# A change to a kernel

A Trainium2 kernel in raw Bass. Each change is traced through the code before it is run; then its result is given, and at the end why.

## The inputs

From the reference program:

~~~python
kernel_name = 'mk_xattn_ffn_d1_seqx_r8_4f8848'
~~~

The reference program's inputs, by name, type and shape:

~~~text
x: float32 [4, 256, 256]
ctx_1024: float32 [4, 256, 128]
L0_xattn_in_proj_w: float32 [256, 128]
L0_xattn_conv_w: float32 [256, 4]
L0_xattn_conv_b: float32 [256]
L0_xattn_x_proj_w: float32 [40, 256]
L0_xattn_dt_proj_w: float32 [256, 8]
L0_xattn_dt_proj_b: float32 [256]
L0_xattn_A_log: float32 [256, 16]
L0_xattn_D: float32 [256]
L0_ffn_sw1: float32 [2, 256, 176]
L0_ffn_sb1: float32 [2, 176]
L0_ffn_sw2: float32 [2, 176, 256]
L0_ffn_sb2: float32 [2, 256]
L0_ffn_rw1: float32 [32, 256, 176]
L0_ffn_rb1: float32 [32, 176]
L0_ffn_rw2: float32 [32, 176, 256]
L0_ffn_rb2: float32 [32, 256]
L0_ffn_router_w: float32 [256, 32]
L0_ffn_router_b: float32 [32]
~~~

## The kernel

This version passes the check below. Parts that the changes do not touch are left out, as marked.

~~~python
from contextlib import ExitStack
import concourse.bass as bass
from concourse import mybir
F32 = mybir.dt.float32
F32R = mybir.dt.float32r
BF16 = mybir.dt.bfloat16
ALU = mybir.AluOpType
ACT = mybir.ActivationFunctionType
AX = mybir.AxisListType
P = 128
B, L, DX = 4, 256, 256
DC_IN = 128
KD = DX // P
NS, DR, KC = 16, 8, 4
NR, NSH, HID, TOPK = 32, 2, 176, 6
NT_S = -(-NSH * HID // P)
NT_R = NR * HID // P
NT = NT_S + NT_R
PAIRS = [[0, 1], [2]] + [[t, t + 1] for t in range(NT_S, NT, 2)]
NP = len(PAIRS)
NPR = NT_R // 2
NC = NS // 2
EPS = 1e-5
LOWEST = -3.0e38
HUGE = 3.0e38
WCH = 4
NW = -(-NT // WCH)
PAR = {}
# ... lines 29 to 33 left out
NPAR = _at
CHUNKS = [(("chunk", c), 5 + (c * 14) // 8) for c in range(NC)]
FRONT = [("xin", 0), ("cv0", 0), ("stats", 0), ("taps", 0), ("rs1", 1), ("econv", 1), ("nb1", 1), ("uclip", 1),
         ("usig", 2), ("u", 2), ("xdbl", 3), ("split0", 3), ("split", 3), ("zsig", 3), ("zmul", 4), ("dt", 4), ("sp", 4),
         ("delta", 4)]
BACK = [("x1", 19), ("mean", 20), ("centre", 20), ("var", 21), ("r2", 21), ("norm", 21), ("xh", 22), ("logits", 22),
        ("xl", 22), ("top", 22), ("ex", 23), ("gates", 23)]
STEPS = FRONT + CHUNKS + BACK
PROLOGUE = ["xin", "cv0", "stats", "rs1", "taps", "econv", "nb1", "uclip", "usig", "u", "xdbl", "zsig", "split0", "zmul",
            "dt", "split", "sp", "delta"] + [n for n, _ in CHUNKS + BACK]
assert sorted(map(str, PROLOGUE)) == sorted(str(n) for n, _ in STEPS)
TURN_AT = 1
SKEW = 3
RING = 4
BIG = 2.0 ** 63
def xattn_ffn_kernel(nc: bass.Bass, xT_d, xr_d, ctx_d, par_d, small_d, w1_d, w2_d, selg_d, selbc_d, out_d):
    ctx = ExitStack()
    with ctx:
        def sb(name, shape, dt=F32):
            return ctx.enter_context(nc.sbuf_tensor(name, shape, dt))
        def ps(name, shape, dt=F32):
            return ctx.enter_context(nc.psum_tensor(name, shape, dt))
        def sem(name):
            return ctx.enter_context(nc.semaphore(name))
        xT = sb("xT", [P, KD, L])
        xr = sb("xr", [P, KD, DX])
        ctxT = sb("ctxT", [P, B, L])
        par = sb("par", [P, NPAR])
        small = sb("small", [NR + NSH, 2 * DX])
        w1h = sb("w1h", [P, NT, KD * P], F32R)
        w1l = sb("w1l", [P, NT, KD * P], F32R)
        w2 = sb("w2", [P, RING, 2, DX])
        w2l = sb("w2l", [P, RING, 2, DX], F32R)
        w2h = sb("w2h", [P, RING, 2, DX], F32R)
        selg = sb("selg", [3 * NR, NT_R, P], BF16)
        selbc = sb("selbc", [3 * 2 * NS, 2 * NS], BF16)
        def pv(name):
            return par[:, PAR[name][0]:PAR[name][1]]
        win, cb, dtb, dd, rb, b1, ident = (pv(n) for n in ("win", "cb", "dtb", "dd", "rb", "b1", "ident"))
        xbc = pv("xbc").rearrange("p (k m) -> p k m", k=KD)
        xdt = pv("xdt").rearrange("p (k m) -> p k m", k=KD)
        cw = pv("cw").rearrange("p (k m) -> p k m", k=KD)
        rw = pv("rw").rearrange("p (k m) -> p k m", k=KD)
# ... lines 77 to 82 left out
        st6 = sb("st6", [P, KD, 6])
        mv = sb("mv", [P, KD, 2])
        rs1 = sb("rs1", [P, KD])
# ... lines 86 to 93 left out
        sz = sb("sz", [P, KD, L])
# ... lines 95 to 98 left out
        x1 = sb("x1", [P, 2, KD, L])
# ... lines 100 to 123 left out
        hg = stage[:].rearrange("p h (a b l) -> p (h a) b l", a=2, b=2)
        hh = sb("hh", [P, 4, 2, L], F32R)
        hl = sb("hl", [P, 4, 2, L], F32R)
        z = [ps(f"z{i}", [P, 2, L]) for i in range(2)]
        gb = [ps(f"gb{i}", [P, 2, L]) for i in range(2)]
        acc = ps("acc", [P, KD, L])
# ... lines 130 to 133 left out
        ld_ctx, ld_par, ld_xr, ld_xT, ld_sel, ld_selg = (sem(n) for n in
                                                         ("ld_ctx", "ld_par", "ld_xr", "ld_xT", "ld_sel", "ld_selg"))
        ld_w1 = [sem(f"ld_w1_{i}") for i in range(2)]
        ld_w2 = [sem(f"ld_w2_{i}") for i in range(RING)]
        w1h_done, w1l_done = sem("w1h_done"), sem("w1l_done")
        dve_step, dve_router_step, act_step = sem("dve_step"), sem("dve_router_step"), sem("act_step")
        aexp_done, aneg_done, const_done = sem("aexp_done"), sem("aneg_done"), sem("const_done")
        names = ["xin_done", "conv_done", "econv_done", "u_done", "dtlo_done", "xdbl_done", "dtl_done", "bcs_done", "dt_done",
                 "v_done", "sp_done", "delta_done", "zz_done", "ez_done", "b_ready", "c_ready", "bu_done", "da_ready",
                 "scan_done", "prod_done", "y_folded", "x1_done", "xs_done", "mean_done", "sq_done", "var_done", "r2_done",
                 "xh_done", "xl_done", "logits_done", "nm_done", "ex_done", "g3_done", "turned", "gates_done",
                 "z_ready", "relu_done", "hg_done", "acc_done", "ot_done", "stored", "aggr_done", "rs1_done", "nb1_done",
                 "cv0_done", "bc0_done", "y_added", "uclip_done", "usig_done", "gb_ready", "hh_done", "hl_done", "w2h_done", "w2l_done"]
        S = {n: sem(n) for n in names}
        block = ctx.enter_context(nc.Block())
        class Steps:
            def __init__(self, eng, s, per):
                self.eng, self.s, self.n, self.per, self.base = eng, s, per, per, 0
            def start(self, b):
                assert self.n == self.per, self.n
                self.n, self.base = 0, b * self.per
            def did(self, ins):
                ins.then_inc(self.s, 1)
                self.n += 1
            def wait(self):
                self.eng.wait_ge(self.s, self.base + self.n)
            def then(self, ins):
                self.did(ins)
                self.wait()
        def run(eng, ffn_pair, ffn_end, step):
            for name in PROLOGUE:
                step(name, 0)
            with eng.Fori(0, B - 1) as i:
                for p in range(NP):
                    ffn_pair(i, p, True)
                ffn_end(i)
            for p in range(NP):
                ffn_pair(B - 1, p, False)
            ffn_end(B - 1)
        def nothing(*_):
            pass
        def beside(p, step, b):
            for name, at in STEPS:
                if at == p:
                    step(name, b)
        def first(name, b):
            return type(b) is int and b == 0
        @block.sync
        def _(eng):
            eng.dma_start(par[:], par_d).then_inc(ld_par, 16)
            eng.dma_start(ctxT[:], ctx_d).then_inc(ld_ctx, 16)
            eng.dma_start(small[:], small_d).then_inc(ld_par, 16)
            eng.dma_start(xr[:], xr_d[:, :, 0, :]).then_inc(ld_xr, 16)
            eng.dma_start(selbc[:], selbc_d).then_inc(ld_sel, 16)
            eng.dma_start(xT[:], xT_d[:, :, 0, :]).then_inc(ld_xT, 16)
            for i in range(NW):
                a, e = i * WCH, min(NT, (i + 1) * WCH)
                if i >= 2:
                    eng.wait_ge(w1l_done, i - 1)
                eng.dma_start(stage[:, i % 2, 0:(e - a) * KD * P].rearrange("p (t m) -> p t m", m=KD * P),
                              w1_d[:, a:e, :]).then_inc(ld_w1[i % 2], 16)
            eng.dma_start(selg[:], selg_d).then_inc(ld_selg, 16)
            def load_w2(p):
                t, n = PAIRS[p][0], len(PAIRS[p])
                eng.dma_start(w2[:, p % RING, 0:n, :], w2_d[:, t:t + n, :]).then_inc(ld_w2[p % RING], 16)
            for p in range(RING):
                load_w2(p)
            def store(b):
                eng.wait_ge(S["ot_done"], b + 2)
                eng.dma_start(out_d[:, :, b, :], x1[:, b % 2]).then_inc(S["stored"], 16)
            with eng.Fori(0, B - 1) as i:
                eng.wait_ge(S["zz_done"], i + 1)
                eng.dma_start(xr[:], xr_d[:, :, i + 1, :]).then_inc(ld_xr, 16)
                eng.wait_ge(S["x1_done"], i + 1)
                eng.dma_start(xT[:], xT_d[:, :, i + 1, :]).then_inc(ld_xT, 16)
                for p in range(NP):
                    eng.wait_ge(S["w2l_done"], i * NP + p + 1)
                    load_w2((p + RING) % NP)
                store(i)
            for p in range(NP - RING):
                eng.wait_ge(S["w2l_done"], (B - 1) * NP + p + 1)
                load_w2(p + RING)
            store(B - 1)
            eng.wait_ge(S["stored"], 16 * (B + 1))
        @block.tensor
        def _(pe):
            def sum_states(c):
                for k in range(KD):
                    for j in range(2):
                        if k + j == 0:
                            pe.wait_ge(S["prod_done"], c + 1)
                        mm = pe.matmul(acc[:, k, :], ident, (pr, ya)[c % 2][:, k, j * L:(j + 1) * L],
                                       start=c + k + j == 0, stop=c == NC - 1 and j == 1, skip_group_check=True)
                mm.then_inc(S["y_added"], 1)
            def step(name, b):
                if name == "xin":
                    if type(b) is int:
                        pe.wait_ge(ld_par, 32)
                        pe.wait_ge(ld_ctx, 16)
                    for k in range(KD):
                        mm = pe.matmul(bb[:, k, :], win[:, k * P:(k + 1) * P], ctxT[:, b, :], start=True, stop=True)
                    mm.then_inc(S["xin_done"], 1)
                elif name == "xdbl":
                    pe.wait_ge(S["u_done"], b + 1)
                    for k in range(KD):
                        mm = pe.matmul(cc[0:DR, 0, :], xdt[:, k, :], u[:, k, :], start=k == 0, stop=k == KD - 1)
                    mm.then_inc(S["dtlo_done"], 1)
                    for k in range(KD):
                        mm = pe.matmul(misc[0:96, 0, :], xbc[:, k, :], u[:, k, :], start=k == 0, stop=k == KD - 1)
                    mm.then_inc(S["xdbl_done"], 1)
                elif name == "dt":
                    pe.wait_ge(S["dtl_done"], b + 1)
                    for k in range(KD):
                        mm = pe.matmul(bb[:, k, :], dtw[:, k * P:(k + 1) * P], dtl, start=True, stop=True)
                    mm.then_inc(S["dt_done"], 1)
                elif type(name) is tuple:
                    c = name[1]
# ... lines 251 to 263 left out
                    for j in range(2):
                        n = NS + 2 * c + j
                        mm = pe.matmul(cc[:, j, :], selbc[:, n:n + 1].broadcast_to([96, P]), bcs[:],
                                       start=True, stop=True)
                    mm.then_inc(S["c_ready"], 1)
                    if first(name, b):
                        if c:
# ... lines 271 to 273 left out
                elif name == "mean":
                    if type(b) is int:
                        pe.wait_ge(const_done, 3)
                    pe.wait_ge(S["x1_done"], b + 1)
                    for k in range(KD):
                        mm = pe.matmul(misc[:, 0, :], meanw[:], x1[:, b % 2, k, :], start=k == 0, stop=k == KD - 1)
                    mm.then_inc(S["mean_done"], 1)
                elif name == "var":
                    pe.wait_ge(S["sq_done"], b + 1)
                    for k in range(KD):
                        mm = pe.matmul(misc[:, 0, :], meanw[:], sq[:, k, :], start=k == 0, stop=k == KD - 1)
                    mm.then_inc(S["var_done"], 1)
                elif name == "logits":
                    pe.wait_ge(S["xs_done"], b + 1)
                    for t in range(2):
                        for k in range(KD):
                            mm = pe.matmul(misc[:, t, 0:NR], xs[:, k, t * P:(t + 1) * P], rw[:, k, :],
                                           start=k == 0, stop=k == KD - 1)
                    mm.then_inc(S["logits_done"], 1)
            def turn(b):
                pe.wait_ge(S["g3_done"], b + 1)
                for t in range(2):
                    pe.transpose(miscb[0:3 * NR, t * P:(t + 1) * P], g3[:, t].rearrange("p a b -> p (a b)"), identb[:])
                for t in range(2):
                    mm = pe.transpose(misc[0:NR + NSH, 1, t * P:(t + 1) * P], g34[:, t, :], ident)
                mm.then_inc(S["turned"], 1)
            def second_layer(b, p):
                pe.wait_ge(S["hl_done"], b * NP + p + 1)
                pe.wait_ge(S["w2l_done"], b * NP + p + 1)
                if p == 0:
                    pe.wait_ge(S["ot_done"], b + 1)
                for i, t in enumerate(PAIRS[p]):
                    lo, hi = w2l[:, p % RING, i, :], w2h[:, p % RING, i, :]
                    hh_, hl_ = hh[:, p % 4, i, :], hl[:, p % 4, i, :]
                    for k in range(KD):
                        one = slice(k * P, (k + 1) * P)
                        pe.matmul(acc[:, k, :], lo[:, one], hh_, start=t + k == 0, stop=False, skip_group_check=True)
                        pe.matmul(acc[:, k, :], hi[:, one], hl_, start=False, stop=False, skip_group_check=True)
                        pe.matmul(acc[:, k, :], hi[:, one], hh_, start=False, stop=False, skip_group_check=True)
                if p == NP - 1:
                    for k in range(KD):
                        mm = pe.matmul(acc[:, k, :], b2x[:, k * P:(k + 1) * P], gT[:], start=False, stop=True,
                                       skip_group_check=True)
                    mm.then_inc(S["acc_done"], 1)
            def pair(b, p, more):
                if p == 0:
                    pe.wait_ge(S["xl_done"], b + 1)
                if p >= 2:
                    pe.wait_ge(S["hg_done"], b * NP + p - 1)
                for i, t in enumerate(PAIRS[p]):
                    if t % WCH == 0:
                        pe.wait_ge(w1l_done, t // WCH + 1)
                    for k in range(KD):
                        one = slice(k * P, (k + 1) * P)
                        xh_, xl_ = xh[:, b % 2, k, :], xl[:, b % 2, k, :]
                        pe.matmul(z[p % 2][:, i, :], w1l[:, t, one], xh_, start=k == 0, stop=False)
                        pe.matmul(z[p % 2][:, i, :], w1h[:, t, one], xl_, start=False, stop=False)
                        mm = pe.matmul(z[p % 2][:, i, :], w1h[:, t, one], xh_, start=False, stop=k == KD - 1)
                mm.then_inc(S["z_ready"], 1)
                if PAIRS[p][0] >= NT_S:
                    if p == TURN_AT + 1:
                        pe.wait_ge(ld_selg, 16)
                        pe.wait_ge(S["gates_done"], b + 1)
                    for i, t in enumerate(PAIRS[p]):
                        mm = pe.matmul(gb[p % 2][:, i, :], selg[:, t - NT_S, :], gst[:], start=True, stop=True)
                    mm.then_inc(S["gb_ready"], 1)
                if p == TURN_AT:
                    turn(b)
                if more:
                    beside(p, step, b + 1)
                if p >= SKEW:
                    second_layer(b, p - SKEW)
            def end(b):
                for p in range(NP - SKEW, NP):
                    second_layer(b, p)
            run(pe, pair, end, step)
        @block.scalar
        def _(act):
# ... lines 352 to 356 left out
            def split_w1(n):
                for i in todo[:n]:
                    a, e = i * WCH, min(NT, (i + 1) * WCH)
                    act.wait_ge(ld_w1[i % 2], 16 * (i // 2 + 1))
                    act.activation(w1h[:, a:e, :].rearrange("p t m -> p (t m)"), stage[:, i % 2, 0:(e - a) * KD * P],
                                   ACT.Copy).then_inc(w1h_done, 1)
                del todo[:n]
            def step(name, b):
                if name == "xin":
                    me.start(b)
                elif name == "rs1":
                    act.wait_ge(S["aggr_done"], b + 1)
                    me.then(act.activation(rs1[:], mv[:, :, 1], ACT.Ln, bias=epsc[:]))
                    act.activation(rs1[:], rs1[:], ACT.Exp, scale=-0.5).then_inc(S["rs1_done"], 1)
                elif name == "cv0":
                    act.wait_ge(S["xin_done"], b + 1)
                    for k in range(KD):
                        ins = act.activation(cv[:, k, :], bb[:, k, :], ACT.Identity, scale=cw[:, k, KC - 1:KC],
                                             bias=cb[:, k:k + 1])
                    ins.then_inc(S["cv0_done"], 1)
                elif name == "econv":
                    act.wait_ge(S["conv_done"], b + 1)
                    act.activation(e1[:], cv[:], ACT.Exp, scale=-1.0).then_inc(S["econv_done"], 1)
                elif name == "usig":
                    act.wait_ge(S["uclip_done"], b + 1)
                    me.then(act.activation(e1[:], e1[:], ACT.Ln))
                    act.activation(e1[:], e1[:], ACT.Exp, scale=-1.0).then_inc(S["usig_done"], 1)
                    if first(name, b):
                        split_w1(1)
                elif name == "zsig":
                    act.wait_ge(S["nb1_done"], b + 1)
                    for k in range(KD):
                        ins = act.activation(sz[:, k, :], xr[:, k, :], ACT.Identity, scale=rs1[:, k:k + 1],
                                             bias=nb1[:, k:k + 1])
                    ins.then_inc(S["zz_done"], 1)
                    act.wait_ge(S["zz_done"], b + 1)
                    me.then(act.activation(ez[:], sz[:], ACT.Exp, scale=-1.0))
                    me.then(act.activation(ez[:], ez[:], ACT.Ln, bias=1.0))
                    act.activation(ez[:], ez[:], ACT.Exp, scale=-1.0).then_inc(S["ez_done"], 1)
                elif name == "split0":
                    act.wait_ge(S["dtlo_done"], b + 1)
                    act.activation(dtl, cc[0:DR, 0, :], ACT.Copy).then_inc(S["dtl_done"], 1)
                    act.wait_ge(S["xdbl_done"], b + 1)
                    act.activation(bcs[:], misc[0:96, 0, :], ACT.Copy).then_inc(S["bc0_done"], 1)
                    if first(name, b):
                        split_w1(1)
                elif name == "sp":
# ... lines 404 to 409 left out
                    for k in range(KD):
                        act.activation(v[:, k, :], bb[:, k, :], ACT.Relu, bias=dtb[:, k:k + 1])
                    me.wait()
                    act.activation(sp[:], sp[:], ACT.Ln, bias=1.0).then_inc(S["sp_done"], 1)
                    if first(name, b):
                        split_w1(1)
                elif type(name) is tuple:
# ... lines 417 to 421 left out
                    for k in range(KD):
                        if c:
                            act.wait_ge(S["scan_done"], (b * NC + c - 1) * KD + k + 1)
                        for j in range(2):
                            n = k * NS + 2 * c + j
                            ins = act.activation(dA[:, k, j * L:(j + 1) * L], delta[:, k, :], ACT.Exp,
                                                 scale=aneg[:, n:n + 1])
                        ins.then_inc(S["da_ready"], 1)
                    if first(name, b):
                        split_w1(1)
# ... lines 432 to 434 left out
                elif name == "r2":
                    act.wait_ge(S["var_done"], b + 1)
                    me.then(act.activation(r2, misc[:, 0, :], ACT.Ln, bias=epsc[:]))
                    act.activation(r2, r2, ACT.Exp, scale=-0.5).then_inc(S["r2_done"], 1)
                elif name == "xh":
                    act.wait_ge(S["xs_done"], b + 1)
                    act.activation(xh[:, b % 2], xs[:], ACT.Copy).then_inc(S["xh_done"], 1)
                elif name == "ex":
                    act.wait_ge(S["nm_done"], b + 1)
                    for t in range(2):
                        ins = act.activation(ex[:, t, :], lg[:, t, 0:NR], ACT.Exp, bias=nm[:, t:t + 1])
                    ins.then_inc(S["ex_done"], 1)
            def pair(b, p, more):
                if first("pair", b) or p == 0:
                    act.wait_ge(w1l_done, NW)
                act.wait_ge(S["z_ready"], b * NP + p + 1)
                for i, t in enumerate(PAIRS[p]):
                    ins = act.activation(hg[:, p % 4, i, :], z[p % 2][:, i, :], ACT.Relu, bias=b1[:, t:t + 1])
                ins.then_inc(S["relu_done"], 1)
                if p:
                    upper_h(b, p - 1)
                n = len(PAIRS[p])
                act.wait_ge(ld_w2[p % RING], b * (16 * NP // RING) + 16 * (p // RING + 1))
                act.activation(w2h[:, p % RING, 0:n, :], w2[:, p % RING, 0:n, :], ACT.Copy).then_inc(S["w2h_done"], 1)
                if p == TURN_AT:
                    act.wait_ge(S["turned"], b + 1)
                    act.activation(gst[:], miscb[0:3 * NR, 0:L], ACT.Copy)
                    act.activation(gT[:], misc[0:NR + NSH, 1, :], ACT.Copy).then_inc(S["gates_done"], 1)
                if more:
                    beside(p, step, b + 1)
            def upper_h(b, p):
                n = len(PAIRS[p])
                act.wait_ge(S["hg_done"], b * NP + p + 1)
                act.activation(hh[:, p % 4, 0:n], hg[:, p % 4, 0:n], ACT.Copy).then_inc(S["hh_done"], 1)
            run(act, pair, lambda b: upper_h(b, NP - 1), step)
        @block.vector
        def _(dve):
            me, own = Steps(dve, dve_step, 18), Steps(dve, dve_router_step, 15)
            dve.memset(epsc[:], EPS).then_inc(const_done, 1)
            dve.memset(meanw[:], 1.0 / DX).then_inc(const_done, 1)
            dve.memset(lg[:], LOWEST).then_inc(S["ot_done"], 1)
            dve.memset(g34[:], 1.0 / NSH).then_inc(S["stored"], 16)
            dve.wait_ge(ld_par, 32)
            dve.tensor_copy(identb[:], ident).then_inc(const_done, 1)
            dve.wait_ge(aexp_done, 1)
            dve.tensor_scalar(aneg[:], aneg[:], -1.0, None, ALU.mult).then_inc(aneg_done, 1)
            def step(name, b):
                if name == "xin":
                    me.start(b)
                elif name == "taps":
                    dve.wait_ge(S["xin_done"], b + 1)
                    dve.wait_ge(S["cv0_done"], b + 1)
                    for s in range(1, KC):
                        if s > 1:
                            me.wait()
                        for k in range(KD):
                            ins = dve.scalar_tensor_tensor(cv[:, k, s:], bb[:, k, 0:L - s],
                                                           cw[:, k, KC - 1 - s:KC - s], cv[:, k, s:],
                                                           ALU.mult, ALU.add)
                            if s < KC - 1:
                                me.did(ins)
                    ins.then_inc(S["conv_done"], 1)
                elif name == "uclip":
                    dve.wait_ge(S["econv_done"], b + 1)
                    dve.tensor_scalar(e1[:], e1[:], BIG, 1.0, ALU.min, ALU.add).then_inc(S["uclip_done"], 1)
                elif name == "u":
                    dve.wait_ge(S["usig_done"], b + 1)
                    dve.tensor_tensor(u[:], cv[:], e1[:], ALU.mult).then_inc(S["u_done"], 1)
                elif name == "split":
                    dve.wait_ge(S["bc0_done"], b + 1)
                    me.then(dve.tensor_tensor(bcr, misc[0:96, 0, :], bcs[:], ALU.subtract))
                    me.then(dve.tensor_copy(bcm, bcr))
                    dve.tensor_copy(bcs[32:64, :], bcm[32:64, :])
                    dve.tensor_tensor(bcs[64:96, :], bcr[64:96, :], bcm[64:96, :],
                                      ALU.subtract).then_inc(S["bcs_done"], 1)
                elif name == "stats":
                    dve.wait_ge(ld_xr, b * 16 + 16)
                    for k in range(KD):
                        me.did(dve.bn_stats(st6[:, k, :], xr[:, k, :]))
                    me.wait()
                    dve.memset(sink[:], 0.0)
                    for k in range(KD):
                        ins = dve.bn_aggr(mv[:, k, :], st6[:, k, :])
                    ins.then_inc(S["aggr_done"], 1)
                elif name == "nb1":
                    dve.wait_ge(S["rs1_done"], b + 1)
                    dve.scalar_tensor_tensor(nb1[:], mv[:, :, 0], -1.0, rs1[:], ALU.mult,
                                             ALU.mult).then_inc(S["nb1_done"], 1)
# ... lines 523 to 529 left out
                elif type(name) is tuple:
# ... lines 531 to 537 left out
                    for k in range(KD):
                        ins = dve.tensor_tensor(bu[:, k, :].rearrange("p (j l) -> p j l", j=2), bb[:],
                                                du[:, k:k + 1, :].broadcast_to([P, 2, L]), ALU.mult)
                    ins.then_inc(S["bu_done"], 1)
                    dve.wait_ge(S["bu_done"], g + 1)
                    for k in range(KD):
                        dve.wait_ge(S["da_ready"], g * KD + k + 1)
                        for j in range(2):
                            one = slice(j * L, (j + 1) * L)
                            ins = dve.tensor_tensor_scan(bu[:, k, one], dA[:, k, one], bu[:, k, one], 0.0, ALU.mult,
                                                         ALU.add)
                        ins.then_inc(S["scan_done"], 1)
                    dve.wait_ge(S["c_ready"], g + 1)
                    for k in range(KD):
                        dve.wait_ge(S["scan_done"], g * KD + k + 1)
                        if first(name, b):
                            if c > 1 and k == 0:
                                dve.wait_ge(S["y_added"], c - 1)
                        elif c > 1:
                            dve.wait_ge(S["y_folded"], ((b - 1) * NC + c - 2) * KD + k + 1)
                        dst = (pr, ya)[c % 2] if first(name, b) else (pr if c else ya)
                        ins = dve.tensor_tensor(dst[:, k, :], bu[:, k, :], cc[:].rearrange("p a b -> p (a b)"), ALU.mult)
                    ins.then_inc(S["prod_done"], 1)
                elif name == "x1":
                    if first(name, b):
                        dve.wait_ge(S["y_added"], NC)
                    else:
                        dve.wait_ge(S["y_folded"], b * NC * KD)
                        dve.wait_ge(S["stored"], b * 16)
                    dve.wait_ge(ld_xT, b * 16 + 16)
                    ysum = acc if first(name, b) else y
                    for k in range(KD):
                        me.did(dve.scalar_tensor_tensor(y[:, k, :], u[:, k, :], dd[:, k:k + 1], ysum[:, k, :], ALU.mult,
                                                        ALU.add))
                    me.wait()
                    me.then(dve.tensor_tensor(y, y, sz[:], ALU.mult))
                    dve.tensor_tensor(x1[:, b % 2], y, xT[:], ALU.add).then_inc(S["x1_done"], 1)
                elif name == "centre":
                    dve.wait_ge(S["mean_done"], b + 1)
                    me.then(dve.tensor_tensor(xc[:], x1[:, b % 2], misc[:, 0:1, :].broadcast_to([P, KD, L]), ALU.subtract))
                    dve.tensor_tensor(sq, xc[:], xc[:], ALU.mult).then_inc(S["sq_done"], 1)
                elif name == "norm":
                    dve.wait_ge(S["r2_done"], b + 1)
                    me.then(dve.scalar_tensor_tensor(n1, misc[:, 0, :], EPS, r2, ALU.add, ALU.mult))
                    me.then(dve.tensor_tensor(n2, n1, r2, ALU.mult))
                    me.then(dve.tensor_scalar(n1, n2, -0.5, 1.5, ALU.mult, ALU.add))
# ... lines 584 to 586 left out
                elif name == "xl":
                    dve.wait_ge(S["xh_done"], b + 1)
                    dve.tensor_tensor(xl[:, b % 2], xs[:], xh[:, b % 2].bitcast(F32), ALU.subtract).then_inc(S["xl_done"], 1)
                elif name == "top":
                    own.start(b)
# ... lines 592 to 599 left out
                elif name == "gates":
# ... lines 601 to 615 left out
                    own.then(dve.tensor_copy(g3[:, :, 1, :], gr[:]))
                    dve.tensor_tensor(g3[:, :, 2, :], gr[:], g3[:, :, 1, :], ALU.subtract).then_inc(S["g3_done"], 1)
            def pair(b, p, more):
                dve.wait_ge(S["relu_done"], b * NP + p + 1)
                n = len(PAIRS[p])
                if PAIRS[p][0] >= NT_S:
                    dve.wait_ge(S["gb_ready"], b * NPR + p - (NP - NPR) + 1)
                    ins = dve.tensor_tensor(hg[:, p % 4], hg[:, p % 4], gb[p % 2][:], ALU.mult)
                else:
                    ins = dve.tensor_scalar(hg[:, p % 4, 0:n], hg[:, p % 4, 0:n], 1.0 / NSH, None, ALU.mult)
                ins.then_inc(S["hg_done"], 1)
                if p:
                    lower_h(b, p - 1)
                if more:
                    beside(p, step, b + 1)
            def lower_h(b, p):
                n = len(PAIRS[p])
                dve.wait_ge(S["hh_done"], b * NP + p + 1)
                dve.tensor_tensor(hl[:, p % 4, 0:n], hg[:, p % 4, 0:n], hh[:, p % 4, 0:n].bitcast(F32),
                                  ALU.subtract).then_inc(S["hl_done"], 1)
            def end(b):
                lower_h(b, NP - 1)
                dve.wait_ge(S["acc_done"], b + 1)
                dve.tensor_tensor(x1[:, b % 2], acc[:], x1[:, b % 2], ALU.add).then_inc(S["ot_done"], 1)
            run(dve, pair, end, step)
        @block.gpsimd
        def _(pool):
            for i in range(NW):
                a, e = i * WCH, min(NT, (i + 1) * WCH)
                pool.wait_ge(w1h_done, i + 1)
                pool.tensor_tensor(w1l[:, a:e, :].rearrange("p t m -> p (t m)"), stage[:, i % 2, 0:(e - a) * KD * P],
                                   w1h[:, a:e, :].rearrange("p t m -> p (t m)").bitcast(F32),
                                   ALU.subtract).then_inc(w1l_done, 1)
            def step(name, b):
                if first(name, b):
                    return
                if type(name) is tuple:
                    c = name[1]
                    if c == 0:
                        return
                    pool.wait_ge(S["prod_done"], b * NC + c + 1)
                    for k in range(KD):
                        if c > 1:
                            pool.wait_ge(S["y_folded"], ((b - 1) * NC + c - 2) * KD + k + 1)
                        pool.tensor_tensor(ya[:, k, :], ya[:, k, :], pr[:, k, :], ALU.add).then_inc(S["y_folded"], 1)
                elif name == "x1":
                    for k in range(KD):
                        pool.wait_ge(S["y_folded"], ((b - 1) * NC + NC - 2) * KD + k + 1)
                        pool.tensor_tensor(y[:, k, :], ya[:, k, 0:L], ya[:, k, L:2 * L],
                                           ALU.add).then_inc(S["y_folded"], 1)
            def pair(b, p, more):
                n = len(PAIRS[p])
                pool.wait_ge(S["w2h_done"], b * NP + p + 1)
                pool.tensor_tensor(w2l[:, p % RING, 0:n, :], w2[:, p % RING, 0:n, :],
                                   w2h[:, p % RING, 0:n, :].bitcast(F32), ALU.subtract).then_inc(S["w2l_done"], 1)
                if more:
                    beside(p, step, b + 1)
            run(pool, pair, nothing, step)
def kernel(**inputs):
    import ml_dtypes
    import numpy as np
    import concourse.bacc as bacc
    from concourse.bass_utils import run_bass_kernel_spmd
    def get(n):
        return np.asarray(inputs[n])
    def halves(a):
        return a.reshape((KD, P) + a.shape[1:]).swapaxes(0, 1)
    x = get("x")
# ... lines 684 to 692 left out
    w2 = np.zeros((NT * P, DX), f32)
# ... lines 694 to 699 left out
    w2 = w2.reshape(NT, P, DX).transpose(1, 0, 2)
    xp = halves(xa["x_proj_w"].T)
    par = np.zeros((P, NPAR), f32)
    def put(name, a):
        par[:, PAR[name][0]:PAR[name][1]] = a.reshape(P, -1)
# ... lines 705 to 716 left out
    small = np.zeros((NR + NSH, 2 * DX), f32)
    small[:DR, :DX] = xa["dt_proj_w"].T
    small[:NR, DX:] = ff["rb2"]
    small[NR:, DX:] = ff["sb2"]
    expert = np.arange(NR * HID) // HID
    selg = np.tile((expert[None, :] == np.arange(NR)[:, None]), (3, 1)).astype(ml_dtypes.bfloat16)
    selbc = np.tile(np.eye(2 * NS), (3, 1)).astype(ml_dtypes.bfloat16)
    arrays = {
        "in_xT": halves(x.transpose(2, 0, 1)),
        "in_xr": halves(x.transpose(1, 0, 2)),
        "in_ctx": get("ctx_1024").transpose(2, 0, 1),
        "in_par": par,
        "in_small": small,
        "in_w1": w1,
        "in_w2": w2,
        "in_selg": selg.reshape(3 * NR, NT_R, P),
        "in_selbc": selbc,
    }
    arrays = {k: np.ascontiguousarray(a) for k, a in arrays.items()}
    nc = bacc.Bacc("TRN2", target_bir_lowering=False, num_devices=1, dynamic_dma_scratch_size=1024)
    args = [nc.dram_tensor(k, a.shape, mybir.dt.from_np(a.dtype), kind="ExternalInput").ap() for k, a in arrays.items()]
    out = nc.dram_tensor("out_0", (P, KD, B, L), F32, kind="ExternalOutput").ap()
# ... lines 739 to 743 left out
~~~

## The check

Each version is built for the chip and then run in the instruction-level simulator with its race detector on. The run must end, and the outputs must be finite and agree with the reference within bounds. A version can fail by a data race, a semaphore race, a deadlock, NaN or inf, wrong values, a read of memory that it has not written, or a refusal by the build. The simulator fills memory that was never written with NaN and refuses most reads of bytes that still belong to an earlier tile.

## Change 1, to the kernel above

~~~diff
--- before.py
+++ after.py
@@ -44,7 +44,8 @@
 assert sorted(map(str, PROLOGUE)) == sorted(str(n) for n, _ in STEPS)
 TURN_AT = 1
 SKEW = 3
-RING = 4
+RING = 6
+SPLIT = [0, 1, 2, 3, 20, 21, 22, 23]
 BIG = 2.0 ** 63
 def xattn_ffn_kernel(nc: bass.Bass, xT_d, xr_d, ctx_d, par_d, small_d, w1_d, w2_d, selg_d, selbc_d, out_d):
     ctx = ExitStack()
@@ -55,16 +56,15 @@
             return ctx.enter_context(nc.psum_tensor(name, shape, dt))
         def sem(name):
             return ctx.enter_context(nc.semaphore(name))
-        xT = sb("xT", [P, KD, L])
-        xr = sb("xr", [P, KD, DX])
+        xr = sb("xr", [P, B, KD, DX])
         ctxT = sb("ctxT", [P, B, L])
         par = sb("par", [P, NPAR])
         small = sb("small", [NR + NSH, 2 * DX])
         w1h = sb("w1h", [P, NT, KD * P], F32R)
         w1l = sb("w1l", [P, NT, KD * P], F32R)
         w2 = sb("w2", [P, RING, 2, DX])
-        w2l = sb("w2l", [P, RING, 2, DX], F32R)
-        w2h = sb("w2h", [P, RING, 2, DX], F32R)
+        w2l = sb("w2l", [P, 4, 2, DX], F32R)
+        w2h = sb("w2h", [P, 4, 2, DX], F32R)
         selg = sb("selg", [3 * NR, NT_R, P], BF16)
         selbc = sb("selbc", [3 * 2 * NS, 2 * NS], BF16)
         def pv(name):
@@ -143,9 +143,12 @@
                  "scan_done", "prod_done", "y_folded", "x1_done", "xs_done", "mean_done", "sq_done", "var_done", "r2_done",
                  "xh_done", "xl_done", "logits_done", "nm_done", "ex_done", "g3_done", "turned", "gates_done",
                  "z_ready", "relu_done", "hg_done", "acc_done", "ot_done", "stored", "aggr_done", "rs1_done", "nb1_done",
-                 "cv0_done", "bc0_done", "y_added", "uclip_done", "usig_done", "gb_ready", "hh_done", "hl_done", "w2h_done", "w2l_done"]
+                 "cv0_done", "bc0_done", "y_added", "uclip_done", "usig_done", "gb_ready", "hh_done", "hl_done", "w2h_done", "w2l_done",
+                 "l2_done"]
         S = {n: sem(n) for n in names}
         block = ctx.enter_context(nc.Block())
+        def wait_w2(eng, b, p):
+            eng.wait_ge(ld_w2[p % RING], b * (16 * NP // RING) + 16 * (p // RING + 1))
         class Steps:
             def __init__(self, eng, s, per):
                 self.eng, self.s, self.n, self.per, self.base = eng, s, per, per, 0
@@ -176,6 +179,10 @@
             for name, at in STEPS:
                 if at == p:
                     step(name, b)
+        def split(b, p):
+            return type(b) is int or p in SPLIT
+        def nth_split(b, p):
+            return b * len(SPLIT) + sum(split(b, q) for q in range(p + 1))
         def first(name, b):
             return type(b) is int and b == 0
         @block.sync
@@ -183,9 +190,9 @@
             eng.dma_start(par[:], par_d).then_inc(ld_par, 16)
             eng.dma_start(ctxT[:], ctx_d).then_inc(ld_ctx, 16)
             eng.dma_start(small[:], small_d).then_inc(ld_par, 16)
-            eng.dma_start(xr[:], xr_d[:, :, 0, :]).then_inc(ld_xr, 16)
+            eng.dma_start(xr[:, 0], xr_d[:, :, 0, :]).then_inc(ld_xr, 16)
             eng.dma_start(selbc[:], selbc_d).then_inc(ld_sel, 16)
-            eng.dma_start(xT[:], xT_d[:, :, 0, :]).then_inc(ld_xT, 16)
+            eng.dma_start(x1[:, 0], xT_d[:, :, 0, :]).then_inc(ld_xT, 16)
             for i in range(NW):
                 a, e = i * WCH, min(NT, (i + 1) * WCH)
                 if i >= 2:
@@ -198,20 +205,20 @@
                 eng.dma_start(w2[:, p % RING, 0:n, :], w2_d[:, t:t + n, :]).then_inc(ld_w2[p % RING], 16)
             for p in range(RING):
                 load_w2(p)
+            for b in range(1, B):
+                eng.dma_start(xr[:, b], xr_d[:, :, b, :]).then_inc(ld_xr, 16)
             def store(b):
                 eng.wait_ge(S["ot_done"], b + 2)
                 eng.dma_start(out_d[:, :, b, :], x1[:, b % 2]).then_inc(S["stored"], 16)
             with eng.Fori(0, B - 1) as i:
-                eng.wait_ge(S["zz_done"], i + 1)
-                eng.dma_start(xr[:], xr_d[:, :, i + 1, :]).then_inc(ld_xr, 16)
-                eng.wait_ge(S["x1_done"], i + 1)
-                eng.dma_start(xT[:], xT_d[:, :, i + 1, :]).then_inc(ld_xT, 16)
+                eng.wait_ge(S["stored"], 16 * i + 16)
+                eng.dma_start(x1[:, (i + 1) % 2], xT_d[:, :, i + 1, :]).then_inc(ld_xT, 16)
                 for p in range(NP):
-                    eng.wait_ge(S["w2l_done"], i * NP + p + 1)
+                    eng.wait_ge(S["l2_done"], i * NP + p + 1)
                     load_w2((p + RING) % NP)
                 store(i)
             for p in range(NP - RING):
-                eng.wait_ge(S["w2l_done"], (B - 1) * NP + p + 1)
+                eng.wait_ge(S["l2_done"], (B - 1) * NP + p + 1)
                 load_w2(p + RING)
             store(B - 1)
             eng.wait_ge(S["stored"], 16 * (B + 1))
@@ -298,18 +305,25 @@
                     mm = pe.transpose(misc[0:NR + NSH, 1, t * P:(t + 1) * P], g34[:, t, :], ident)
                 mm.then_inc(S["turned"], 1)
             def second_layer(b, p):
-                pe.wait_ge(S["hl_done"], b * NP + p + 1)
-                pe.wait_ge(S["w2l_done"], b * NP + p + 1)
+                if split(b, p):
+                    pe.wait_ge(S["hl_done"], nth_split(b, p))
+                    pe.wait_ge(S["w2l_done"], nth_split(b, p))
+                else:
+                    pe.wait_ge(S["hg_done"], b * NP + p + 1)
+                    wait_w2(pe, b, p)
                 if p == 0:
                     pe.wait_ge(S["ot_done"], b + 1)
                 for i, t in enumerate(PAIRS[p]):
-                    lo, hi = w2l[:, p % RING, i, :], w2h[:, p % RING, i, :]
-                    hh_, hl_ = hh[:, p % 4, i, :], hl[:, p % 4, i, :]
                     for k in range(KD):
                         one = slice(k * P, (k + 1) * P)
-                        pe.matmul(acc[:, k, :], lo[:, one], hh_, start=t + k == 0, stop=False, skip_group_check=True)
-                        pe.matmul(acc[:, k, :], hi[:, one], hl_, start=False, stop=False, skip_group_check=True)
-                        pe.matmul(acc[:, k, :], hi[:, one], hh_, start=False, stop=False, skip_group_check=True)
+                        parts = [(w2[:, p % RING, i, one], hg[:, p % 4, i, :])]
+                        if split(b, p):
+                            lo, hi = w2l[:, p % 4, i, one], w2h[:, p % 4, i, one]
+                            parts = [(lo, hh[:, p % 4, i, :]), (hi, hl[:, p % 4, i, :]), (hi, hh[:, p % 4, i, :])]
+                        for n, (weights, h) in enumerate(parts):
+                            mm = pe.matmul(acc[:, k, :], weights, h, start=t + k + n == 0, stop=False,
+                                           skip_group_check=True)
+                mm.then_inc(S["l2_done"], 1)
                 if p == NP - 1:
                     for k in range(KD):
                         mm = pe.matmul(acc[:, k, :], b2x[:, k * P:(k + 1) * P], gT[:], start=False, stop=True,
@@ -386,7 +400,7 @@
                 elif name == "zsig":
                     act.wait_ge(S["nb1_done"], b + 1)
                     for k in range(KD):
-                        ins = act.activation(sz[:, k, :], xr[:, k, :], ACT.Identity, scale=rs1[:, k:k + 1],
+                        ins = act.activation(sz[:, k, :], xr[:, b, k, :], ACT.Identity, scale=rs1[:, k:k + 1],
                                              bias=nb1[:, k:k + 1])
                     ins.then_inc(S["zz_done"], 1)
                     act.wait_ge(S["zz_done"], b + 1)
@@ -451,11 +465,12 @@
                 for i, t in enumerate(PAIRS[p]):
                     ins = act.activation(hg[:, p % 4, i, :], z[p % 2][:, i, :], ACT.Relu, bias=b1[:, t:t + 1])
                 ins.then_inc(S["relu_done"], 1)
-                if p:
+                if p and split(b, p - 1):
                     upper_h(b, p - 1)
-                n = len(PAIRS[p])
-                act.wait_ge(ld_w2[p % RING], b * (16 * NP // RING) + 16 * (p // RING + 1))
-                act.activation(w2h[:, p % RING, 0:n, :], w2[:, p % RING, 0:n, :], ACT.Copy).then_inc(S["w2h_done"], 1)
+                if split(b, p):
+                    n = len(PAIRS[p])
+                    wait_w2(act, b, p)
+                    act.activation(w2h[:, p % 4, 0:n, :], w2[:, p % RING, 0:n, :], ACT.Copy).then_inc(S["w2h_done"], 1)
                 if p == TURN_AT:
                     act.wait_ge(S["turned"], b + 1)
                     act.activation(gst[:], miscb[0:3 * NR, 0:L], ACT.Copy)
@@ -466,7 +481,10 @@
                 n = len(PAIRS[p])
                 act.wait_ge(S["hg_done"], b * NP + p + 1)
                 act.activation(hh[:, p % 4, 0:n], hg[:, p % 4, 0:n], ACT.Copy).then_inc(S["hh_done"], 1)
-            run(act, pair, lambda b: upper_h(b, NP - 1), step)
+            def end(b):
+                if split(b, NP - 1):
+                    upper_h(b, NP - 1)
+            run(act, pair, end, step)
         @block.vector
         def _(dve):
             me, own = Steps(dve, dve_step, 18), Steps(dve, dve_router_step, 15)
@@ -510,7 +528,7 @@
                 elif name == "stats":
                     dve.wait_ge(ld_xr, b * 16 + 16)
                     for k in range(KD):
-                        me.did(dve.bn_stats(st6[:, k, :], xr[:, k, :]))
+                        me.did(dve.bn_stats(st6[:, k, :], xr[:, b, k, :]))
                     me.wait()
                     dve.memset(sink[:], 0.0)
                     for k in range(KD):
@@ -563,7 +581,6 @@
                         dve.wait_ge(S["y_added"], NC)
                     else:
                         dve.wait_ge(S["y_folded"], b * NC * KD)
-                        dve.wait_ge(S["stored"], b * 16)
                     dve.wait_ge(ld_xT, b * 16 + 16)
                     ysum = acc if first(name, b) else y
                     for k in range(KD):
@@ -571,7 +588,7 @@
                                                         ALU.add))
                     me.wait()
                     me.then(dve.tensor_tensor(y, y, sz[:], ALU.mult))
-                    dve.tensor_tensor(x1[:, b % 2], y, xT[:], ALU.add).then_inc(S["x1_done"], 1)
+                    dve.tensor_tensor(x1[:, b % 2], y, x1[:, b % 2], ALU.add).then_inc(S["x1_done"], 1)
                 elif name == "centre":
                     dve.wait_ge(S["mean_done"], b + 1)
                     me.then(dve.tensor_tensor(xc[:], x1[:, b % 2], misc[:, 0:1, :].broadcast_to([P, KD, L]), ALU.subtract))
@@ -624,17 +641,18 @@
                 else:
                     ins = dve.tensor_scalar(hg[:, p % 4, 0:n], hg[:, p % 4, 0:n], 1.0 / NSH, None, ALU.mult)
                 ins.then_inc(S["hg_done"], 1)
-                if p:
+                if p and split(b, p - 1):
                     lower_h(b, p - 1)
                 if more:
                     beside(p, step, b + 1)
             def lower_h(b, p):
                 n = len(PAIRS[p])
-                dve.wait_ge(S["hh_done"], b * NP + p + 1)
+                dve.wait_ge(S["hh_done"], nth_split(b, p))
                 dve.tensor_tensor(hl[:, p % 4, 0:n], hg[:, p % 4, 0:n], hh[:, p % 4, 0:n].bitcast(F32),
                                   ALU.subtract).then_inc(S["hl_done"], 1)
             def end(b):
-                lower_h(b, NP - 1)
+                if split(b, NP - 1):
+                    lower_h(b, NP - 1)
                 dve.wait_ge(S["acc_done"], b + 1)
                 dve.tensor_tensor(x1[:, b % 2], acc[:], x1[:, b % 2], ALU.add).then_inc(S["ot_done"], 1)
             run(dve, pair, end, step)
@@ -664,12 +682,13 @@
                         pool.tensor_tensor(y[:, k, :], ya[:, k, 0:L], ya[:, k, L:2 * L],
                                            ALU.add).then_inc(S["y_folded"], 1)
             def pair(b, p, more):
-                n = len(PAIRS[p])
-                pool.wait_ge(S["w2h_done"], b * NP + p + 1)
-                pool.tensor_tensor(w2l[:, p % RING, 0:n, :], w2[:, p % RING, 0:n, :],
-                                   w2h[:, p % RING, 0:n, :].bitcast(F32), ALU.subtract).then_inc(S["w2l_done"], 1)
                 if more:
                     beside(p, step, b + 1)
+                if split(b, p):
+                    n = len(PAIRS[p])
+                    pool.wait_ge(S["w2h_done"], nth_split(b, p))
+                    pool.tensor_tensor(w2l[:, p % 4, 0:n, :], w2[:, p % RING, 0:n, :],
+                                       w2h[:, p % 4, 0:n, :].bitcast(F32), ALU.subtract).then_inc(S["w2l_done"], 1)
             run(pool, pair, nothing, step)
 def kernel(**inputs):
     import ml_dtypes
~~~

### Trace

1. The diff, in order.
   - `RING` goes from 4 to 6, and `SPLIT` holds pairs 0-3 and 20-23.
   - `xT` goes, `xr` gains a batch axis, and `w2l`/`w2h` are fixed at 4 slots.
   - Semaphore `l2_done` and helpers `wait_w2`, `split` and `nth_split` are added.
   - Sync loads batch 0 of xT into `x1[:, 0]`, issues three `xr` loads up front, loads later xT into `x1[:, (i + 1) % 2]` after a wait on `stored`, and refills `w2` after `l2_done`.
   - PE's `second_layer` gets a one-matmul path on `w2` and `hg`, and increments `l2_done`.
   - ACT, DVE and Pool make their halves only for split pairs; `xr` reads are indexed by `b`.
   - DVE's `x1` loses its wait on `stored` and adds in place.
   - Pool's w2l work moves behind `beside`.

2. Constants. NSH*HID = 352 gives NT_S = 3; NT_R = 44; NT = 47; the pairs are [0,1], [2] and 22 more, so NP = 24. 24 is a multiple of 6 and of 4, so both slot sequences repeat every batch. `16 * NP // RING` is 64, four loads per slot per batch, and p = 23 in batch 0 waits for 16*(3+1) = 64. These agree.

3. Do the split counts match? In the loop `b` is not an int, so 8 increments happen per batch. Pair 20 of loop batch 1 waits for 8+5 = 13. The tail has b = 3 as an int: pair 0 waits for 25 and pair 23 for 24+24 = 48. Three loop batches leave 24 before it. ACT, DVE, Pool and PE all use the same predicate, so `nth_split` closes this.

4. Can `w2h`, `w2l` or `hg` be overwritten under PE? ACT writes slot p%4 after `act.wait_ge(S["z_ready"], b * NP + p + 1)`. PE issues that z work after `second_layer(b, p - 4)`, the end of `pair(p - 1)`. The Trainium skill's TensorE page says MATMULs start and complete in program order, so pair p-4 has finished reading. For p = 0, pair 20 and the later ones ran before it, by the previous batch's `end`. Pool's read of `w2h` and DVE's read of `hg` precede the waits on `w2l_done` and `hl_done` that PE made. For an unsplit pair PE waits on `hg_done` before it reads `hg`. Ordered.

5. `w2` refill: Sync waits `l2_done` at i*24+p+1 and then writes slot (p+6)%24%6 = p%6. A split pair's ACT and Pool reads precede `w2l_done`, on which PE waited; an unsplit pair's reads are PE's own. One load per `ld_w2` slot is in flight. No fault here.

6. PSUM and operands. `acc` is 2*256*4 = 2048 bytes, one bank. `start=t + k + n == 0` is true only for pair 0's first matmul, which is always split, so the bank is cleared once. `w2` is F32; the dtype of `hg` comes from `stage`, whose line is left out, but `stage` is read as an F32 operand beside bitcasts to F32. N = 256 is within 512. Nothing illegal is visible.

7. Does moving Pool's subtraction deadlock? PE's `second_layer(p - 3)` needs `w2l_done` of p-3, hence Pool's `beside(p - 3)`, hence DVE's and PE's `beside(p - 3)`, which PE issued three pairs earlier. No cycle appears in the printed lines.

8. Space: `xT` frees 2 KiB, `xr` adds 6 KiB and `w2` adds 4 KiB, net 8 KiB per partition. Many allocations are left out, so the total cannot be formed.

9. Is the `x1` buffer free for the xT load? At i = 1 the target is `x1[:, 0]`, and `stored` must reach 32: the memset's 16 plus store 0's 16. Store 0 follows `ot_done`. The buffer itself is safe; the removed DVE wait is covered through `ld_xT`.

10. The removed `eng.wait_ge(S["x1_done"], i + 1)` also kept one load on `ld_xT` at a time. What replaces it at i = 0? `stored` >= 16 is met by DVE's memset at the start. Before that Sync waits only for `w1l_done` up to 10 (NW = 12, i = 11). ACT splits w1 in usig, split0, sp and the chunks, so ten splits can be done by chunk 7 or earlier, while DVE's `x1` of batch 0 comes after all chunks. So load 1 on `ld_xT` can be issued before DVE passes `dve.wait_ge(ld_xT, b * 16 + 16)` with value 16. Nothing has waited for load 0 by then.

11. Does issue order close that? The DMA page of the Trainium skill says the 16 engines finish independently, completion is not FIFO per issuing engine, and two DMAs in flight on one semaphore can pass a wait before the first has landed. So the value 16 can be met by increments of both loads. It stays open.

12. `ld_xr` is the same question. Load 0 is consumed in time: ACT's `rs1`, which needs `aggr_done` after DVE's wait for 16, precedes the splits in usig and later, so `w1l_done` of 10 lies after it unless left-out lines split most of w1 first. But `for b in range(1, B)` then issues three loads on `ld_xr` with no wait between them. Batch 1's `stats` waits for 32, and batch 2's for 48. With three DMAs pending, 32 = 16 + 16 can be made up of parts of loads 1, 2 and 3. No line waits for 64 before batch 1 reads `xr[:, 1]`. In the old code the next load was held by `zz_done`, so at most one was pending.

13. The consequence: the waits for `ld_xr` >= 32 and `ld_xT` >= 16 can each be met by different increments, and the reads behind them may see bytes not landed. The fault lies in the semaphore's meaning, with a data race only as its result. Finite data and correct values in a lucky order would not remove it.

14. Weighing: the halves, the ring and the buffers are ordered. The shared load semaphores are not, and the `ld_xr` case exists on every schedule since the three loads are issued back to back. The space total is unknown and is a lesser risk. The forecast is a semaphore race on `ld_xT` or `ld_xr`.

Verdict before the run: it fails with a semaphore race (chance of passing: 17 in 100).

### Result

The version failed with a semaphore race.

~~~text
SemaphoreRace: DVE (I-3770) waits for semaphore $102 ld_xr >= 32, which can be met by SP (I-87) (incremented it to 32) and also by SP (I-89) (incremented it to 64): on hardware the wait may pass after either.
~~~

## Trying a fix

Step 12 found this fault: DVE's `ld_xr` >= 32 is `stats` of batch 1, while SP's I-87 (to 32) and I-89 (to 64) belong to the unspaced `xr` loads. Each load must follow its predecessor's increment. Step 10's slip on `ld_xT` needs the same order.

~~~diff
--- before.py
+++ after.py
@@ -207,4 +207,5 @@
                 load_w2(p)
             for b in range(1, B):
+                eng.wait_ge(ld_xr, 16 * b)
                 eng.dma_start(xr[:, b], xr_d[:, :, b, :]).then_inc(ld_xr, 16)
             def store(b):
@@ -213,4 +214,5 @@
             with eng.Fori(0, B - 1) as i:
                 eng.wait_ge(S["stored"], 16 * i + 16)
+                eng.wait_ge(ld_xT, 16 * i + 16)
                 eng.dma_start(x1[:, (i + 1) % 2], xT_d[:, :, i + 1, :]).then_inc(ld_xT, 16)
                 for p in range(NP):
~~~

Before load b on `ld_xr`, Sync waits for 16 * b; before load i + 1 on `ld_xT`, for 16 * i + 16. Every later increment then follows those a consumer counted, so neither threshold is ambiguous. The new waits concern only loads already issued and add no deadlock. Buffers and split counts appear ordered. The remaining risk is a fault in the ring or halves hidden behind this message, or one resting on left-out lines. Chance of passing: 85 in 100.

The patched version passed the check.

The pass confirms that the spaced loads end the race on `ld_xr`; it was not run on a chip. The patch orders more than needed and gives up the overlap of the three prefetches. "Step 10's slip on `ld_xT` needs the same order" is false: the waited w1 loads were issued after load 0 and show that it has ended. Each later load on `ld_xT` comes after `store(i)`, whose wait on `ot_done` follows DVE's wait for the load before. The wait for 16 before `xr` load 1 is likewise spare.

## Why change 1 failed

The rule is in the Trainium skill's DMA page: the engines finish independently, and DMAs in flight on one semaphore can fill each other's count. On a chip, six engines ahead by all three `xr` loads would give 18 increments beyond load 0's 16, while ten have given none. In the original kernel, the wait on `zz_done` before each next `xr` load left one pending.

The trace in hindsight. The forecast was right. Step 12 decided it: three unspaced loads, waits of 32 and 48.

Step 11's conclusion, that on `ld_xT` "the value 16 can be met by increments of both loads", is false. It rests on step 10's "Nothing has waited for load 0 by then", which overlooks the w1 loads. Step 13 repeats the error where it says of `ld_xT` >= 16 that it "can each be met by different increments", and step 14 where it counts `ld_xT` among the semaphores that are not ordered.

Before load 1 is issued, Sync has waited for `w1l_done` of 10, so w1 loads issued after xT load 0 had reached their full count. Both have 128 partitions outermost and use 16 engines; the DMA page says each increment lands after every earlier write from its engine. `ld_xT` is therefore already 16. The patched version adds a wait there, so its pass does not test this point; the failing run's message names `ld_xr` alone.

Steps 6, 7, 8, 10 and 12 touch left-out lines; the patched version's pass shows no deadlock or space failure in that check.

To carry over. When a change prefetches several DMAs on one semaphore, check that each wait asks for the total of all loads that can be pending, or that a wait separates them. Before calling an older load pending, check whether a later full-width DMA from the same queue has already been waited for.
